# A change to a kernel

A Trainium2 kernel in raw Bass. Each change is traced through the code before it is run; then its result is given, and at the end why.

## The inputs

From the reference program:

~~~python
kernel_name = 'mk_gnn_ffn_d2_gnn_r8_9377a1'
~~~

The reference program's inputs, by name, type and shape:

~~~text
x: float32 [6250, 256]
src: int32 [100000]
dst: int32 [100000]
edge_weight: float32 [100000]
L0_gnn_w_nbr: float32 [256, 256]
L0_gnn_w_own: float32 [256, 256]
L0_gnn_bias: float32 [256]
L0_ffn_Wr: float32 [256, 8]
L0_ffn_br: float32 [8]
L0_ffn_ln_g: float32 [8, 256]
L0_ffn_ln_b: float32 [8, 256]
L0_ffn_W1: float32 [8, 256, 1024]
L0_ffn_b1: float32 [8, 1024]
L0_ffn_W2: float32 [8, 1024, 256]
L0_ffn_b2: float32 [8, 256]
L1_gnn_W: float32 [3, 256, 256]
L1_gnn_b: float32 [3, 256]
L1_gnn_gamma: float32 [3, 256]
L1_gnn_beta: float32 [3, 256]
L1_ffn_W_fx: float32 [256, 512]
L1_ffn_b_fx: float32 [512]
L1_ffn_W_x: float32 [256, 512]
L1_ffn_b_x: float32 [512]
L1_ffn_W_slice: float32 [64, 64]
L1_ffn_b_slice: float32 [64]
L1_ffn_W_q: float32 [64, 64]
L1_ffn_W_k: float32 [64, 64]
L1_ffn_W_v: float32 [64, 64]
L1_ffn_W_out: float32 [512, 256]
L1_ffn_b_out: float32 [256]
L1_ffn_temperature: float32 [1, 8, 1, 1]
~~~

## The kernel

This version passes the check below. Parts that the changes do not touch are left out, as marked.

~~~python
from contextlib import ExitStack
import concourse.bass as bass
from concourse import mybir
P = 128
F32 = mybir.dt.float32
BF16 = mybir.dt.bfloat16
F32R = mybir.dt.float32r
U8 = mybir.dt.uint8
I32 = mybir.dt.int32
U32 = mybir.dt.uint32
ALU = mybir.AluOpType
ACT = mybir.ActivationFunctionType
# ... lines 13 to 22 left out
ET = -(-E // P)
# ... lines 24 to 37 left out
LOADS = 8
AW = D + 1
FAR = 1 << 27
NE = 8
HID = 1024
HJ = HID // P
BR = 2 * P
COLS = (2 * N + NE * (P - 1)) // P
SINGLES = NE + (COLS - NE) % 2
WHOLE = (COLS - SINGLES) // 2
NBLK = WHOLE + SINGLES
SLOTS = COLS * P
FIVE = WHOLE // SINGLES
LAYERS = 3
TPB = 2
LAG = 3
BATCHES = NB - LAG + 1
TAIL = NT - (NB - LAG) * TPB
HEADS = 8
DH = 64
GS = 64
PAIRS = HEADS // 2
PRM = KD + KD + HJ
G = 4
EG = -(-ET // G)
HOTS, LEAD = 8, 6
HEADS_W = HEADS * GS
GB, GP = 8, 2
LOW = P // 4
EP = -(-ET // GP)
RG = 16
MAXDEG = 48
CHAINS = 2
PC = 7
PT = NT // PC
AB, CV = 4, 3
ORDER = (0, 1, 2, 3, 4, 5, 6)
AHEAD_MM = 40
EARLY = (16, 44)
LATE = 56
PLACED = 1
SEEN, SHIFTS, COUNTING = 48, 4, (4, 12, 19, 25)
SLACK = 12
LANES, DOUBTS, ASIDE = 6, 21, 5
SHIFT = 10
class Pass:
    def __init__(self, f, end, late, apart, ahead, lead):
        self.F, self.END, self.LATE = f, end, late
        self.AHEAD, self.LEAD = ahead, lead
        self.TD = 16 * f - 8
        self.GT = ET - self.TD
        self.GG = -(-self.GT // GB)
        self.MM, self.PIECES = f * NT, f * PT
        self.EACH = [landed(self.GT, self.GT, RG, x) for x in range(RG // Q)]
        out = [(t, 2, 16 * (t + 2) + 2 * GB) for t in range(f, NT - 2, 2)]
        taken = [at for _, _, at in out]
        for t in range(0, f, 2):
            n = min(2, f - t)
            at = self.bucket_done(t + n - 1) + late
            while min(abs(at - x) for x in taken) < apart:
                at += 1
            out.append((t, n, at))
            taken.append(at)
        self.GROUPS = sorted(out, key=lambda a: a[2]) + [(NT - 2, 2, ET + 2)]
        self.FIRST = [sum(n for _, n, _ in self.GROUPS[:k]) for k in range(len(self.GROUPS) + 1)]
        ats = [at for _, _, at in self.GROUPS]
        assert min(b - a for a, b in zip(ats, ats[1:])) >= apart
    def quota(self, s):
        if s >= self.END:
            return self.MM
        at = max(s - self.TD - self.LEAD + 1, 0)
        return min(self.MM, self.AHEAD + -(-at * (self.MM - self.AHEAD) // (self.END - self.TD - self.LEAD)))
    def bucket_done(self, i):
        return min(s for s in range(self.TD, ET) if self.quota(s) >= NT * (i + 1))
    def group_of(self, t):
        return next(k for k, (a, n, _) in enumerate(self.GROUPS) if a <= t < a + n)
    def tiles_of(self, h):
        return range(h * GB, min(h * GB + GB, self.GT))
    def rows_of(self, h):
        return -(-len(self.tiles_of(h)) // GP) * LOW
# ... lines 118 to 124 stand in the diff
GGM = -(-GM // GB)
PIECES = WIDE.PIECES
BUCKET = 20
CELLS = P * NT * P
assert CELLS <= 1 << BUCKET
MOVED = 32
LT, TURN = 19, 4
RINGED = {1: FN + 1, 2: FN + 1, 3: FN}
RELOADED = FN + 1
assert LT == FN - TURN and RELOADED % 2 == 0
PARTS = [(c, a, z) for c in ORDER for a, z in ((0, 3), (3, 5), (5, 7))]
def slot(l, t):
    return LT + t % TURN if t < RINGED[l] else t
def earlier(l):
    done = [PASSES[j] for j in range(1, l)]
    return (sum(p.GT for p in done), sum(p.GG for p in done), sum(p.PIECES for p in done), sum(p.F for p in done))
def build(nc, ins, out, dram):
    with ExitStack() as top:
        def sb(name, shape, dt=F32, ctx=top):
            return ctx.enter_context(nc.sbuf_tensor(name, shape, dt))
        def pb(name, ctx, shape=(P, 512), dt=F32):
            return ctx.enter_context(nc.psum_tensor(name, list(shape), dt))
        def sem(name):
            return top.enter_context(nc.semaphore(name))
        def here():
            return -(-nc.sbuf_base // 32) * 32
        c = dict(ident=sb("ident", [P, P]), eps=sb("eps", [P, 1]), valid=sb("valid", [P, NT]), acc_at=here(), ACC=sb("ACC", [P, NT + 1, AW]),
                 mvx=sb("mvx", [P, NT, 2]), rsx=sb("rsx", [P, NT]))
        with ExitStack() as g:
            c.update(
                lane=sb("lane", [P, P], F32, g), x_at=here(), X=sb("X", [P, NT, D], F32, g),
                ones_row=sb("ones_row", [P, NT], F32, g),
                src_at=here(), step_src=sb("step_src", [P, STEPS + R], I32, g), step_dst=sb("step_dst", [P, STEPS + AHEAD], F32, g),
                step_w=sb("step_w", [P, STEPS], F32, g), step_off=sb("step_off", [P, STEPS], I32, g),
                dinv=sb("dinv", [P, NT], F32, g), apart=sb("apart", [P, 1], I32, g),
                mask=sb("mask", [P, 2, EG], F32, g), step_low=sb("step_low", [P, GM], F32, g), target=sb("target", [P, GGM], F32, g),
                mv=sb("mv", [P, NT, 2], F32, g), rs=sb("rs", [P, NT], F32, g),
            )
            c["ring"] = gather_ring(dram["table"], sem)
            c.update(s_clear=sem("a_clear"), s_x2=sem("a_x2"), s_hd=sem("a_hd"),
                     s_moved=[sem(f"a_moved{k}") for k in range(NG)])
            c["moe_at"] = here()
            moe = dict(
                wt=sb("moe_w", [P, 2, NT], F32, g), pos=sb("moe_pos", [P, 2, NT], I32, g), inv=sb("moe_inv", [P, COLS], I32, g),
                put=sb("moe_put", [P, COLS], I32, g),
                expert=sb("moe_expert", [P, NBLK], I32, g), top=sb("moe_top", [P, NT, 2], F32, g),
                idx=sb("moe_idx", [P, NT, 2], U32, g), prm=sb("moe_prm", [P, NE, PRM], F32, g),
            )
            prologue(nc, ins, dram, c, sb, pb, sem)
            c["place_at"] = here()
            d = dict(place=sb("place_d", [P, TD], I32, g), one=sb("one_d", [P, TD], U8, g), s_ed=sem("d_ed"), s_ix=sem("d_ix"),
                     s_acc=[sem(f"d_acc{k}") for k in range(CHAINS)])
            apart = nc.values_load(c["apart"][0:1, 0:1], min_val=0, max_val=1,
                                   skip_runtime_bounds_check_because="it is the minimum of 1 and a count")
            with nc.If(apart > 0):
                general_lists(nc, ins, dram, c, sb, pb)
            first_steps(nc, ins, dram, c, moe, d, sb, pb, sem)
            mixture(nc, ins, dram, c, moe, d, sb, pb, sem)
            convolutions(nc, ins, out, dram, c, moe, d, sb, pb, sem)
def prologue(nc, ins, dram, c, sb, pb, sem):
    with ExitStack() as ctx:
        xn = sb("xn_a", [P, 4 * TG, D], F32, ctx)
        zero = sb("zero_a", [P, D], F32, ctx)
        stat = sb("stat_a", [P, TG, 6], F32, ctx)
        sd = sb("sd_a", [P, NT], F32, ctx)
        src_t = sb("src_t", [P, EC, P], I32, ctx)
        dst_t = sb("dst_t", [P, EC, P], I32, ctx)
        w_t = sb("w_t", [P, EC, P], F32, ctx)
        src_f = sb("src_f", [P, EC, P], F32, ctx)
        dst_f = sb("dst_f", [P, EC, P], F32, ctx)
        dcol = sb("dcol", [P, EC * P], F32, ctx)
        lane_i = sb("lane_i_a", [P, 2, ET], I32, ctx)
        low_i = dst_t[:, :, :].rearrange("p c e -> p (c e)")
        turned_d, turned_s = (t[:, :, :].rearrange("p c e -> p (c e)") for t in (dst_f, src_f))
        pairs, wide = turned_d[:, 0:EP], turned_s[:, 0:EP - 1]
        aside = turned_s[:, EP:EP + TD - TM]
        base = turned_d[:, EP:EP + 2 * GGM].rearrange("p (k g) -> p k g", k=2)
        now_i = sb("now_i", [FL, FW + 2], I32, ctx)
        falls = sb("falls", [FL, FW], F32, ctx)
        deg_i = sb("deg_i", [P, 2, TD], I32, ctx)
# ... lines 205 to 445 left out
    pos_i, number, cnt, tot, off, before, now, stage, pW, pC, dst_i, ones = (t[k] for k in (
        "pos_i", "number", "cnt", "tot", "off", "before", "now", "stage", "pW", "pC", "dst_i", "ones"))
# ... lines 448 to 593 left out
def step_lists(nc, dram, c, sb, pb, own):
# ... lines 595 to 597 left out
    with ExitStack() as ctx:
# ... lines 599 to 694 left out
        def _(pe):
# ... lines 696 to 698 left out
            for k in range(EC):
                pe.wait_ge(s_sel, k + 1)
                for q, lst in enumerate((src_f, dst_f, w_f, tile_f)):
# ... lines 702 to 846 left out
def add_group(c, v, bank, g, off, width):
    acc = c["ACC"][:, :, :].rearrange("p t d -> p (t d)")
    for k, lanes in enumerate((acc[:, 0:NT * AW], acc[:, AW:(NT + 1) * AW])):
# ... lines 850 to 1334 left out
        before = sb("before", [P, P], F32, ctx)
# ... lines 1336 to 1781 left out
def convolutions(nc, ins, out, dram, c, moe, d, sb, pb, sem):
    with ExitStack() as ctx:
# ... lines 1784 to 1823 left out
        with nc.Else():
            with ExitStack() as own:
                b.update(z=sb("z_h", [P, 2, D], F32, own), xin=sb("xin_h", [P, 2, D], F32, own),
                         xt=sb("xt_h", [P, 2, D], F32, own))
                d.update(rows=sb("rows_h", [P, RG, D], F32, own), hot=sb("hot_h", [P, 2 * GB, LOW], F32, own),
                         mid=c["step_off"][:, 256:256 + 2 * D].bitcast(F32).rearrange("p (k d) -> p k d", k=2), spread=place,
                         piece=[nc.alloc_sbuf_tensor_at(f"piece_h{k}", [P, PC, P], U8, offset=at) for k, at in enumerate(
# ... lines 1831 to 1926 left out
def combine(nc, ins, dram, c, moe, d, b, e, q, bank, sb, sem):
    w, vec, xin, xt, pT, pM = b["w"], b["vec"], b["xin"], b["xt"], b["pT"], b["pM"]
    with ExitStack() as ctx:
# ... lines 1930 to 1938 left out
        def _(sp):
# ... lines 1940 to 1948 left out
            for k, name in enumerate(("L1_gnn_b", "L1_gnn_gamma", "L1_gnn_beta")):
# ... lines 1950 to 2079 left out
def fold_sync(sp, ins, e, f):
# ... lines 2081 to 2083 left out
    for n, name in enumerate(("L1_ffn_W_slice", "L1_ffn_W_q", "L1_ffn_W_k", "L1_ffn_W_v")):
# ... lines 2085 to 2195 left out
                    v.scalar_tensor_tensor(out=z[:, u, :], in0=z[:, u, :], scalar=rs[:, u:u + 1], in1=row(2, l),
                                           op0=ALU.mult, op1=ALU.add).then_inc(q["z3"], 1)
            with v.Fori(1, LAYERS) as l:
                steps_vector(nc, c, r, v, b["pS"], D, l)
                v.wait_ge(r["s_add"], (l + 1) * STEPS + OH)
                settle(v)
                with v.Fori(0, NG) as g:
                    v.wait_ge(q["xin"], l * NT + g * TG)
                    epilogue(l - 1, g)
            steps_vector(nc, c, r, v, b["pS"], D, LAYERS)
            v.wait_ge(r["s_add"], (LAYERS + 1) * STEPS + OH)
            v.wait_ge(c["s_x2"], 16 * NG + 16)
            with v.Fori(0, NG) as g:
                epilogue(LAYERS - 1, g)
                v.wait_ge(q["z3"], (LAYERS - 1) * NT + g * TG + TG)
                for u in range(TG):
                    t = g * TG + u
                    v.scalar_tensor_tensor(out=c["ACC"][:, t, 0:D], in0=z[:, u, :], scalar=0.0, in1=c["X"][:, t, :],
                                           op0=ALU.max, op1=ALU.add).then_inc(q["zz"], 1)
                result_moments(v, c, b, q, g * TG, TG)
def layers_hybrid(nc, ins, dram, c, b, d, e, q):
    z, vec, xin, xt, stat, mv, sd, rs = (b[k] for k in ("z", "vec", "xin", "xt", "stat", "mv", "sd", "rs"))
    bank = d["bank"]
    pD = bank[6:8]
    pT, pM = ([bank[k][:, 0:D], bank[k][:, D:2 * D]] for k in (4, 5))
    pL, pU = bank[4], bank[5]
    pS = [bank[k][:, a * D:(a + 1) * D] for k in (1, 3) for a in range(2)]
    r = c["ring"]
    tables = [dram["table"], dram["table1"], dram["table2"]]
    BEFORE = [landed(ET, ET, R, x) for x in range(RG // Q)]
    TAB = 16 * NG
    TILES = len(WIDE.GROUPS)
    assert all(len(p.GROUPS) == TILES for p in PASSES.values())
    PIECED = sum(p.PIECES for p in PASSES.values())
    LAST_OF = NARROW.GROUPS
    FLUSH = ET - 3
    TURNS, LOGITS, WEIGHTS = 12, 14, 29
    BEHIND = {1: 6, 2: 6, LAYERS: 8}
    SOFTMAX, SUMMED, NEXT = 24, 29, 6
    def dinv(t):
        return c["dinv"][:, t:t + 1]
    def sums_bank(l, m):
        return bank[0 if l == LAYERS else m % 2]
    def lanes_bank(l, m):
        return bank[2 if l == LAYERS else 2 + m % 2]
    def landed_before(l, x):
        return BEFORE[x] + sum(PASSES[j].EACH[x] for j in range(1, l))
    def used(l, s):
        return earlier(l)[2] + PASSES[l].quota(s) // PC
    def piece_of(n):
        l = next(j for j in PASSES if n < earlier(j + 1)[2])
        return n - earlier(l)[2]
    def turned_by(s):
        return sum(1 for _, _, at in LAST_OF if at + TURNS < s)
    def weighed_by(s):
        return sum(1 for _, n, at in LAST_OF for u in range(n) if at + WEIGHTS + NEXT * u <= s)
    def un_of(k, u):
        return e["un"][k % 2 * 2 + u]
    def weights_view(a):
        return a.rearrange("(p t) n -> p t n", p=P)
    def group_at(l, t):
        return PASSES[l].GROUPS[PASSES[l].group_of(t)][2]
    def parted():
        out = {}
        for l in range(1, LAYERS):
            p, steps = PASSES[l], []
            for j, g in enumerate(ORDER):
                at = min(s for s in range(p.TD, ET) if p.quota(s) >= p.MM - (PT - 1 - j) * PC) + 2
                ready = max(group_at(l, t) + (16 if t < RELOADED else 13) + BEHIND[l] for t in range(g * PC, g * PC + PC))
                steps.append(max([at, ready] + [x + 3 for x in steps[-1:]]))
            out[l] = [x + k for x in steps for k in range(3)]
        return out
    SPLIT = parted()
    NP = len(PARTS)
    both = d["parts"]
    def part(k):
        g, a, z = PARTS[k]
        return g * PC + a, g * PC + z
    BACK = [k for k in range(NP) if part(k)[0] < RELOADED]
    assert all(part(k)[1] <= RELOADED for k in BACK)
# ... lines 2276 to 2281 stand in the diff
    def nth_back(l, k):
        return (l - 1) * len(BACK) + BACK.index(k)
    FINAL, BACKED = (RAW[x][1] + 16 * len(range(x, LOADED, 3)) for x in (1, 2))
    def part_of(t):
        return next(k for k in range(NP) if part(k)[0] <= t < part(k)[1])
    def stored(l, t):
        return TAB + 16 * (TILES * (l - 1) + PASSES[l].group_of(t) + 1)
    FINALS = [k for k, (t, _, _) in enumerate(LAST_OF) if t < FN]
    def converted(l, s):
        return min(used(l, s - 1 - BEHIND[l]) + CV, PIECED)
    with nc.Block() as block:
        @block.sync
        def _(sp):
            def piece(n):
                i, k = piece_of(n) // PT, ORDER[n % PT]
                if n >= AB:
                    sp.wait_ge(d["s_conv"], n - AB + 1)
                sp.dma_start(d["piece"][n % AB][:, :, :], dense_piece(dram, i, k)).then_inc(d["s_piece"][n % AB], 16)
            def store(l, k):
                t, n, _ = PASSES[l].GROUPS[k]
                table = tables[l].rearrange("(t p) d -> p t d", p=P)
                sp.wait_ge(q["h"], l * NT + PASSES[l].FIRST[k + 1])
                sp.wait_ge(q["tab"], TAB + 16 * (TILES * (l - 1) + k))
                x = slot(l, t)
                sp.dma_start(table[:, t:t + n, :], c["ACC"][:, x:x + n, 0:D]).then_inc(q["tab"], 16)
            def rows_back(l, k):
                a, z = part(k)
                table = tables[l].rearrange("(t p) d -> p t d", p=P)
                sp.wait_ge(d["s_used"], earlier(l + 1)[2] - PT + 1 + k // 3)
                sp.wait_ge(q["tab"], max(stored(l, t) for t in range(a, z)))
                n = nth_back(l, k)
                if n >= 3:
                    sp.wait_ge(*back(n - 3))
                sp.dma_start(both.place(a, z), table[:, a:z, :]).then_inc(back(n)[0], 16)
                if l == LAYERS - 1 and a <= FN < z:
                    sp.wait_ge(*back(LOADED - 4))
                    sp.dma_start(c["ACC"][:, FN, 0:D], table[:, FN, :]).then_inc(back(LOADED - 1)[0], 16)
            def final(k):
                t, n, _ = LAST_OF[k]
                sp.wait_ge(q["zz"], 3 * NARROW.FIRST[k] + n)
                sp.wait_ge(d["s_final"], FINAL + 16 * FINALS.index(k))
                x = slot(LAYERS, t)
                sp.dma_start(dram["x2"].rearrange("(p t) d -> p t d", p=P)[:, t:t + n, :], c["ACC"][:, x:x + n, 0:D]).then_inc(d["s_final"], 16)
            def finals_back():
                sp.wait_ge(d["s_final"], FINAL + 16 * len(FINALS))
                sp.wait_ge(e["s_un"], NARROW.FIRST[FINALS[-1] + 1])
                sp.dma_start(c["ACC"][:, 0:FN, 0:D], dram["x2"].rearrange("(p t) d -> p t d", p=P)[:, 0:FN, :]).then_inc(d["s_back"], 16)
            def residual(k):
                t, n, _ = LAST_OF[k]
                if k >= 2:
                    sp.wait_ge(q["zz"], 3 * NARROW.FIRST[k - 1])
                sp.wait_ge(c["s_x2"], 16 * (NG + k))
                sp.dma_start((xin, xt)[k % 2][:, 0:n, :], dram["x2"].rearrange("(p t) d -> p t d", p=P)[:, t:t + n, :]).then_inc(c["s_x2"], 16)
            def weights(k):
                t, n, _ = LAST_OF[k]
                for u in range(n):
                    o = NARROW.FIRST[k] + u
                    sp.wait_ge(e["s_swt"], o + 1)
                    sp.wait_ge(e["s_kept"], 16 * o)
                    sp.dma_start(weights_view(dram["sw"])[:, t + u, :], e["stage"][o % 2]).then_inc(e["s_kept"], 16)
            loaded = 0
            for l, p in PASSES.items():
                for s in range(p.TD, ET):
                    while loaded < min(used(l, s - 1 - BEHIND[l]) + AB + CV - 1 if s > p.TD else earlier(l)[2] + AB, PIECED):
                        piece(loaded)
                        loaded += 1
                    for k, (t, n, at) in enumerate(p.GROUPS):
                        if l < LAYERS and s == at + 14 + BEHIND[l]:
                            store(l, k)
                        if l == LAYERS and s == at - 12:
                            if k == 0:
                                sp.wait_ge(q["M"], LAYERS * NT + 1)
                            residual(k)
                        if l == LAYERS and s == at + 12 and k in FINALS:
                            final(k)
                        if l == LAYERS and s == at + WEIGHTS + 10:
                            weights(k)
                    for k in BACK:
                        if l < LAYERS and s == SPLIT[l][k]:
                            rows_back(l, k)
                if l < LAYERS:
                    for k, (t, n, at) in enumerate(p.GROUPS):
# ... lines 2364 to 2368 left out
            for k, (_, _, at) in enumerate(LAST_OF):
# ... lines 2370 to 2386 left out
        def _(pe):
# ... lines 2388 to 2454 left out
            def node_turns(k):
                _, n, _ = LAST_OF[k]
                pe.wait_ge(e["s_un"], NARROW.FIRST[k] + n)
# ... lines 2458 to 2464 left out
            def node_logits(k, u):
                o = NARROW.FIRST[k] + u
# ... lines 2467 to 2471 left out
            def node_weights(k, u):
                o = NARROW.FIRST[k] + u
# ... lines 2474 to 2482 left out
            def sliced(s):
                for k, (_, n, at) in enumerate(LAST_OF):
# ... lines 2485 to 2492 left out
            for l, p in PASSES.items():
# ... lines 2494 to 2496 left out
                for i in range(p.GT):
# ... lines 2498 to 2503 left out
                    if l < LAYERS:
                        for k, (_, _, at) in enumerate(p.GROUPS):
# ... lines 2506 to 2512 left out
                if l < LAYERS:
                    for k, (_, _, at) in enumerate(p.GROUPS):
# ... lines 2515 to 2525 left out
        def _(act):
# ... lines 2527 to 2566 left out
            for l in range(1, LAYERS):
                p = PASSES[l]
                for s in range(p.TD, ET + 30):
                    for k, (_, _, at) in enumerate(p.GROUPS):
# ... lines 2571 to 2578 left out
                    for k in range(NP):
                        if s == FIRSTS[l][k]:
                            first_parts(l, k)
                    conversions(converted(l, min(s, ET)))
            def result_root(k):
                t, n, _ = LAST_OF[k]
                act.wait_ge(q["zz"], 3 * NARROW.FIRST[k + 1])
                act.wait_ge(e["s_rsx"], k)
                act.activation(e["sdx"][:, 0:n], c["mvx"][:, t:t + n, 1], ACT.Sqrt, bias=c["eps"][:, 0:1]).then_inc(e["s_sdx"], 1)
            def turned(k):
                _, n, _ = LAST_OF[k]
                act.wait_ge(e["s_T"], k + 1)
                act.activation(e["ut"][:, 0:n, :].rearrange("p u d -> p (u d)"), pU[:, 0:n * D], ACT.Copy).then_inc(e["s_ut"], 1)
            def exponentials(k, u):
                act.wait_ge(e["s_sub"], NARROW.FIRST[k] + u + 1)
                act.activation(e["zs"][:, u, :], e["zs"][:, u, :], ACT.Exp).then_inc(e["s_exp"], 1)
            def turned_weights(k, u):
                o = NARROW.FIRST[k] + u
                act.wait_ge(e["s_W"], o + 1)
                if o >= 2:
                    act.wait_ge(e["s_kept"], 16 * (o - 1))
                act.activation(e["stage"][o % 2], pU[:, :], ACT.Copy).then_inc(e["s_swt"], 1)
            for s in range(NARROW.TD, ET + WEIGHTS + 18):
                for k, (_, n, at) in enumerate(LAST_OF):
                    if s == at + 3:
                        root(LAYERS, k)
                    if s == at + 12:
                        result_root(k)
                    if s == at + TURNS + 8:
                        turned(k)
                    for u in range(n):
                        if s == at + SOFTMAX + 2 + NEXT * u:
                            exponentials(k, u)
                        if s == at + WEIGHTS + 8 + NEXT * u:
                            turned_weights(k, u)
                conversions(converted(LAYERS, min(s, ET)))
        @block.vector
        def _(v):
            def row(k, l):
                return vec[:, k, l - 1, :]
            def hots(l, h):
                tiles = PASSES[l].tiles_of(h)
                n, x = len(tiles), PASSES[l].TD - TM + tiles[0]
                v.tensor_tensor(d["hot"][:, h % 2 * GB:h % 2 * GB + n, :],
                                c["lane"][:, 0:LOW].rearrange("p (o l) -> p o l", o=1).to_broadcast([P, n, LOW]),
                                c["step_low"][:, x:x + n].rearrange("p (t o) -> p t o", o=1).to_broadcast([P, n, LOW]),
                                ALU.is_equal).then_inc(r["s_hot"], n)
            def kept(l, h):
                p = PASSES[l]
                m, k, x = earlier(l)[1] + h, p.rows_of(h), (p.TD - TM) // GB + h
                v.wait_ge(r["s_mm"], ET + m + 1)
                v.tensor_scalar(d["spread"][:, m % 2, :], c["lane"][:, :], c["target"][:, x:x + 1], None, ALU.is_equal)
                v.tensor_copy(d["mid"][0:k, m % 2, :], sums_bank(l, m)[0:k, 0:D]).then_inc(d["s_mid"], 1)
            offs, rested = {}, [0]
            def added(l, h):
                m, g = earlier(l)[1] + h, PASSES[l].TD // G + GB // G * h
                if h % 4 == 0:
                    loaded = bucket_offsets(nc, c, g, min(LOADS, EG - g))
                    offs.update({h + k: loaded[GB // G * k] for k in range(4) if GB // G * k < len(loaded)})
                v.wait_ge(d["s_spread"], m + 1)
                v.wait_ge(r["s_add"], 2 * (EG + m))
                if rested[0]:
                    v.wait_ge(d["s_third"], rested[0])
                if l == LAYERS and h == 0:
                    v.wait_ge(*back(LOADED - 1))
                add_group(c, v, lanes_bank(l, m), g, offs[h], D)
            def dense_sum(l, i):
                o = earlier(l)[3] + i
                v.wait_ge(d["s_used"], PT * (o + 1))
                if i < RINGED[l]:
                    if i < TURN:
                        v.wait_ge(q["tab"], TAB + 16 * TILES * (l - 1))
                    elif l < LAYERS:
                        v.wait_ge(q["tab"], stored(l, i - TURN))
                    else:
                        v.wait_ge(d["s_final"], FINAL + 16 * (FINALS.index(NARROW.group_of(i - TURN)) + 1))
                    v.tensor_reduce(c["ACC"][:, slot(l, i), 0:D], pD[o % 2][:, :].rearrange("p (k d) -> p d k", k=2), AX.X, ALU.add).then_inc(d["s_sum"], 2)
                else:
                    v.tensor_tensor(c["ACC"][:, i, 0:D], pD[o % 2][:, D:2 * D], c["ACC"][:, i, 0:D], ALU.add).then_inc(d["s_sum"], 1)
                    v.wait_ge(d["s_sum"], 2 * o + 1)
                    v.tensor_tensor(c["ACC"][:, i, 0:D], pD[o % 2][:, 0:D], c["ACC"][:, i, 0:D], ALU.add).then_inc(d["s_sum"], 1)
            def second_parts(l, k):
                a, z = part(k)
                if l == 0:
                    v.wait_ge(c["s_hd"], PARTS[k][0] + 1)
                else:
                    v.wait_ge(d["s_first"], 1 + (l - 1) * NP + k + 1)
                rows = both.place(a, z) if l > 0 and k in BACK else c["ACC"][:, a:z, 0:D]
                v.tensor_tensor(both.seconds(a, z), rows, both.firsts(a, z).bitcast(F32), ALU.subtract).then_inc(d["s_third"], 1)
# ... lines 2668 to 2676 stand in the diff
                t, n, at = p.GROUPS[k]
                v.wait_ge(r["s_add"], 2 * (EG + earlier(l)[1] + (p.GG if at >= ET else (at - p.TD) // GB - 1)))
                if t < p.F:
                    v.wait_ge(d["s_sum"], 2 * (earlier(l)[3] + t + n))
                if l < LAYERS:
                    v.wait_ge(q["xin"], l * NT + p.FIRST[k])
                for u in range(n):
                    v.scalar_tensor_tensor(out=z[:, u, :], in0=c["ACC"][:, slot(l, t + u), 0:D], scalar=dinv(t + u),
                                           in1=row(0, l), op0=ALU.mult, op1=ALU.add).then_inc(q["z"], 1)
            def stats(l, k):
                _, n, _ = PASSES[l].GROUPS[k]
                v.wait_ge(q["z"], (l - 1) * NT + PASSES[l].FIRST[k] + n)
                if l == LAYERS and k > 0:
                    v.wait_ge(q["zz"], 3 * PASSES[l].FIRST[k])
                for u in range(n):
                    v.bn_stats(stat[:, u, :], z[:, u, :]).then_inc(q["stat"], 1)
            def aggregates(l, k):
                _, n, _ = PASSES[l].GROUPS[k]
                v.wait_ge(q["stat"], l * NT + PASSES[l].FIRST[k] + n)
                for u in range(n):
                    v.bn_aggr(mv[:, u, :], stat[:, u, :]).then_inc(q["mv"], 1)
            def deviations(l, k):
                _, n, _ = PASSES[l].GROUPS[k]
                v.wait_ge(q["sd"], NG + (l - 1) * TILES + k + 1)
                v.reciprocal(rs[:, 0:n], sd[:, 0:n]).then_inc(q["rs"], 1)
            def gains(l, k):
                _, n, _ = PASSES[l].GROUPS[k]
                for u in range(n):
                    v.scalar_tensor_tensor(out=z[:, u, :], in0=z[:, u, :], scalar=mv[:, u, 0:1], in1=row(1, l),
                                           op0=ALU.subtract, op1=ALU.mult).then_inc(q["z2"], 1)
            def shifts(l, k):
                _, n, _ = PASSES[l].GROUPS[k]
                v.wait_ge(q["rs"], NG + (l - 1) * TILES + k + 1)
                v.wait_ge(q["z2"], (l - 1) * NT + PASSES[l].FIRST[k] + n)
                for u in range(n):
                    v.scalar_tensor_tensor(out=z[:, u, :], in0=z[:, u, :], scalar=rs[:, u:u + 1], in1=row(2, l),
                                           op0=ALU.mult, op1=ALU.add).then_inc(q["z3"], 1)
            def results(l, k):
                t, n, _ = PASSES[l].GROUPS[k]
                v.wait_ge(q["z3"], (l - 1) * NT + PASSES[l].FIRST[k] + n)
                v.wait_ge(c["s_x2"], 16 * (NG + k + 1))
                for u in range(n):
                    v.scalar_tensor_tensor(out=c["ACC"][:, slot(l, t + u), 0:D], in0=z[:, u, :], scalar=0.0, in1=(xin, xt)[k % 2][:, u, :],
                                           op0=ALU.max, op1=ALU.add).then_inc(q["zz"], 1)
            def result_stats(l, k):
                t, n, _ = PASSES[l].GROUPS[k]
                v.wait_ge(q["zz"], PASSES[l].FIRST[k] * 3 + n)
                for u in range(n):
                    v.bn_stats(stat[:, u, :], c["ACC"][:, slot(l, t + u), 0:D]).then_inc(q["zz"], 1)
            def result_moments(l, k):
                t, n, _ = PASSES[l].GROUPS[k]
                v.wait_ge(q["zz"], PASSES[l].FIRST[k] * 3 + 2 * n)
                for u in range(n):
                    v.bn_aggr(c["mvx"][:, t + u, :], stat[:, u, :]).then_inc(q["zz"], 1)
            def nodes(l, k, u):
                if u == 0:
                    sums(l, k)
                elif u == 1:
                    stats(l, k)
                elif u == 2:
                    aggregates(l, k)
                elif u == 5:
                    deviations(l, k)
                elif u == 6:
                    gains(l, k)
                elif u == 7:
                    shifts(l, k)
                elif u == 9 and l == LAYERS:
                    results(l, k)
                elif u == 10 and l == LAYERS:
                    result_stats(l, k)
                elif u == 11 and l == LAYERS:
                    result_moments(l, k)
                elif u == 13 and l == LAYERS:
                    result_deviations(k)
                elif u == 14 and l == LAYERS:
                    normalised(k)
                elif l == LAYERS:
                    for x in range(PASSES[l].GROUPS[k][1]):
                        softmax(k, x, u - NEXT * x)
# ... lines 2757 to 2760 left out
            def normalised(k):
                t, n, _ = LAST_OF[k]
                v.wait_ge(e["s_rsx"], k + 1)
                if k >= 2:
                    v.wait_ge(e["s_S"], NARROW.FIRST[k - 1] + 1)
# ... lines 2766 to 2768 left out
            def softmax(k, x, u):
                o, t = NARROW.FIRST[k] + x, LAST_OF[k][0] + x
# ... lines 2771 to 2789 left out
                elif u == SUMMED + 2:
                    v.wait_ge(e["s_inv"], o + (2 if t == NT - 1 else 1))
                    v.wait_ge(e["s_S"], NARROW.FIRST[k] + 1)
# ... lines 2793 to 2797 left out
            for l, p in PASSES.items():
# ... lines 2799 to 2803 left out
                for i in range(p.GT + 2):
# ... lines 2805 to 2815 left out
                    for k, (_, _, at) in enumerate(p.GROUPS):
# ... lines 2817 to 2823 left out
                for s in range(ET + 2, ET + 2 + (28 if l < LAYERS else SUMMED + 10)):
                    for k, (_, _, at) in enumerate(p.GROUPS):
# ... lines 2826 to 3084 left out
def project(nc, out, dram, c, e, bank, s_kept, sem):
# ... lines 3086 to 3088 left out
    with nc.Block() as block:
# ... lines 3090 to 3105 left out
        def _(pe):
            for k, (first, end) in enumerate(SPANS):
# ... lines 3108 to 3150 left out
~~~

## The check

Each version is built for the chip and then run in the instruction-level simulator with its race detector on. The run must end, and the outputs must be finite and agree with the reference within bounds. A version can fail by a data race, a semaphore race, a deadlock, NaN or inf, wrong values, a read of memory that it has not written, or a refusal by the build. The simulator fills memory that was never written with NaN and refuses most reads of bytes that still belong to an earlier tile.

## Change 1, to the kernel above

~~~diff
--- before.py
+++ after.py
@@ -118,7 +118,7 @@
 def landed(k, tiles, ring, x):
     return sum(1 for i in range(min(tiles, k // Q * Q + Q)) if i % ring // Q == x)
 WIDE, NARROW = Pass(27, 752, 7, 10, AHEAD_MM, 0), Pass(23, 728, 10, 14, AHEAD_MM, 0)
-PASSES = {1: Pass(27, 752, 7, 10, 0, 9), 2: WIDE, 3: NARROW}
+PASSES = {1: Pass(27, 752, 7, 10, 0, 5), 2: WIDE, 3: NARROW}
 F, TD, FN, TM = WIDE.F, WIDE.TD, NARROW.F, NARROW.TD
 ED = TD * P
 GM = ET - TM
@@ -2276,6 +2276,7 @@
     FIRSTS = {l: [max(x + (3 if n in BACK else 0) - n for n, x in enumerate(SPLIT[l][:k + 1])) + k for k in range(NP)] for l in SPLIT}
     LOADED = 2 * len(BACK) + 1
     RAW = [(d["s_raw"], 0), (d["s_final"], MOVED), (d["s_back"], 3 * 16)]
+    SECONDS = {l: [x + 1 if x < ET - 20 else max(x + 1, ET + 9 + k) for k, x in enumerate(FIRSTS[l])] for l in FIRSTS}
     def back(n):
         s, base = RAW[n % 3]
         return s, base + 16 * (n // 3 + 1)
@@ -2668,9 +2669,9 @@
                 rested[0] = l * NP + k + 1
             def parts(l, s):
                 for k in range(NP):
-                    if l == 1 and s == PASSES[l].TD + k:
+                    if l == 1 and s == PASSES[l].TD + k // 2:
                         second_parts(0, k)
-                    if l < LAYERS and s == FIRSTS[l][k] + 1:
+                    if l < LAYERS and s == SECONDS[l][k]:
                         second_parts(l, k)
             def sums(l, k):
                 p = PASSES[l]
~~~

### Trace

1. The diff, hunk by hunk.
   - `PASSES[1]` becomes `Pass(27, 752, 7, 10, 0, 5)`: LEAD falls from 9 to 5. It touches `quota`, `bucket_done`, `GROUPS`, `FIRST`, and through them `SPLIT`, `FIRSTS`, `used`, `converted`.
   - A new table `SECONDS` is built from `FIRSTS` and `ET`.
   - In `parts`, the layer-0 calls move from step `TD + k` to `TD + k // 2`; the later ones move from `FIRSTS[l][k] + 1` to `SECONDS[l][k]`. Touched: `both.seconds`, `s_third`, `rested`, `s_hd`, `s_first`.

2. LEAD in numbers. F = 27 gives TD = 16*27 - 8 = 424, END = 752, MM = 27*NT. With AHEAD = 0, `at = max(s - 424 - LEAD + 1, 0)` and the quota is ceil(at*MM/(328 - LEAD)). Before: the first nonzero quota is at s = 433, divisor 319. After: s = 429, divisor 323. At s = 751, at = 751 - 424 - 4 = 323, so the quota is MM exactly; from END on it is MM. The curve is consistent at both ends.

3. Do dense matmuls now start before layer-0 operands exist? NT = PC*PT = 49 if PT is 7; NP = 21 parts. Before, seconds ran at 424..444, one per step. After, k // 2 puts them at 424..434, two per step. The first seven-tile chunk needs parts 0, 1, 2: finished at step 425 rather than 426. The rate after is 1323/323, about 4.1 per step, so chunk 2 begins about 1.7 steps after chunk 1 and chunk 7 about 10 steps in, near 439. Vector has part 20 at 434. Old: chunk 7 near 433 + 42/4.15 = 443, part 20 at 444. The new arrangement is ahead by a few steps.

4. Does PE wait on `s_third`? PE's dense lines are left out. What depends on emission order is a deadlock: vector at step s waits PE progress of about step s. `added` waits `s_spread` and `s_add`, and `dense_sum` waits `s_used`; with seconds issued earlier, PE is not held longer by these.

5. Does the doubled layer-0 rate block on something late? `second_parts(0,k)` waits `s_hd >= PARTS[k][0] + 1`; who raises it is in left-out code, but it concerns layer-0 tables, not layer-1 PE steps, going by the name and by its l == 0 use. It reads `c["ACC"][:, a:z, 0:D]` and `both.firsts`. Ordering by that wait is unchanged per part.

6. Counts on `s_third`. `rested[0] = l * NP + k + 1` needs calls in order k within l and all of l before l + 1. Layer 0: k // 2 is nondecreasing and the loop runs k ascending, so order holds. Layer 1: is `SECONDS` nondecreasing? FIRSTS values: running maximum plus k, so strictly rising. For x < ET - 20 the value is x + 1; afterwards max(x + 1, ET + 9 + k), also strictly rising, and above any x + 1 of the first kind. Each k fires once if s reaches the value.

7. Does s reach it? For l < LAYERS the tail loop is `range(ET + 2, ET + 30)`, last s = ET + 29. The delayed value for k = 20 is ET + 29 if `FIRSTS[20]` is at most ET + 28. That fits exactly. ACT's loop runs to ET + 29 for FIRSTS, so a late FIRSTS of ET + 29 would give ET + 30; old code had the same x + 1 bound, so FIRSTS[20] was at most ET + 28. With LEAD 5 it depends on GROUPS: the last group at ET + 2 gives ready = ET + 2 + 13 + 6 = ET + 21 for the tile 47, 48 chunk, which is ORDER's last, parts 18, 19, 20. SPLIT there is ET + 21, 22, 23 (tiles 42..48 are not in BACK). FIRSTS with no +3: the running max of x - n is ET + 3, so FIRSTS = ET + 21..23 unless an earlier BACK part dominates. SECONDS for k = 18..20: max(ET + 22, ET + 27) = ET + 27, 28, 29. All reached.

8. Could delayed seconds meet a vector wait that needs them? Between ET - 19 and ET + 29 vector runs `nodes`, and the last dense tiles of layer l are complete at END = 752. Old seconds overwrite `both`; writing later relaxes that reuse. Could ACT's `first_parts` wait for an earlier `s_third`? Its body is unseen. `rows_back` waits only `s_used`, `tab`, `back(n - 3)` and, for one part, `back(LOADED - 4)`. The wait `back(n - 3)` orders loads only; `both.place` is the landing area, not shown to rotate. Each part has its own place by (a, z), apparently.

9. Does the delay starve layer 2? WIDE has AHEAD_MM = 40, so PE issues 40 matmuls at its TD, after vector's tail; all 21 parts are issued by then. GROUPS spacing: the assertion `>= apart` could fail with LEAD 5, since the loop avoids conflicts for f-tiles only; `at` is shifted until 10 from each taken, so only the (NT - 2) tail at ET + 2 could be near. Even groups end at bucket_done(26) + 7, below 760, and the piling is small. The count of GROUPS is unchanged, so `TILES` holds.

10. Ranking: no certain fault. The riskiest is the last seconds at ET + 29, closed by `range(ET + 2, ET + 2 + 28)`; next, unseen PE waits. The forecast is a pass.

Verdict before the run: it passes the check (chance of passing: 71 in 100).

### Result

The version passed the check. It also gave the right result on a Trainium2 chip.

## Why change 1 passed

A near version deadlocked:

~~~text
DeadlockException: Deadlock detected!
simulate(): machine quiescent with 6 timeline(s) still parked — deadlock:
  Core 0: PE waits for DVE, DVE waits for PE.
  The program has branches, so an instruction said to be still to come may never run.
  Core 0: PE is stuck at I-38326 (EventSemaphore, just before kernel.py:2423): h_third (Sem241) is 41 and must be >= 42. DVE I-49799 (TensorTensor, kernel.py:2668) would add 1, but comes 677 instructions after I-48385, where DVE is stuck; 19 more instructions would add to it.
[cut]
~~~

From that version to this one:

~~~diff
--- before.py
+++ after.py
@@ -2277,5 +2277,5 @@
     LOADED = 2 * len(BACK) + 1
     RAW = [(d["s_raw"], 0), (d["s_final"], MOVED), (d["s_back"], 3 * 16)]
-    SECONDS = {l: [x + 1 if x < ET - 20 else max(x + 1, ET + 10 + k) for k, x in enumerate(FIRSTS[l])] for l in FIRSTS}
+    SECONDS = {l: [x + 1 if x < ET - 20 else max(x + 1, ET + 9 + k) for k, x in enumerate(FIRSTS[l])] for l in FIRSTS}
     def back(n):
         s, base = RAW[n % 3]
~~~

The riskiest place is the end of the delay. `SECONDS` postpones the parts whose `FIRSTS` reach `ET - 20` or later, and Vector issues one only when `s == SECONDS[l][k]`. The post-layer loop for l < LAYERS is `range(ET + 2, ET + 2 + 28)`, whose last step is ET + 29. With 21 parts (k = 0..20), `ET + 9 + k` puts part 20 at ET + 29, the last step available, and `FIRSTS[20]` of about ET + 23 keeps `x + 1` below that. No part is dropped.

The near version used `ET + 10 + k`, so part 20 fell at ET + 30, outside the loop, and its `second_parts` was never issued. The message fits: `h_third` is 41, which is 21 parts of layer 0 plus 20 of layer 1, and PE needs 42. The next increments, one plus 19 more, make 20, likely layer 2's parts, again one short. The first of them sits 677 instructions beyond the point where DVE is stuck waiting for PE, so neither engine moves.

The rule comes from the code: a call selected by equality with a loop step must fall inside that loop, unless code after the loop issues it. The simulator's message confirms the count. The chip run also gave the right result.

The trace in hindsight. Step 7 decided it: "max(ET + 22, ET + 27) = ET + 27, 28, 29. All reached", against the 28-step tail. One number is false: step 9's "PE issues 40 matmuls at its TD". For WIDE, `at` is 1 at s = TD, so the quota is 40 + ceil(1283/328) = 44; nothing hangs on it.

Guesses: step 5 on who raises `s_hd`, step 8 on `both` and the unseen `first_parts`, step 9 on PE coming "after vector's tail" and on the piling of groups. Step 4 rested on left-out PE lines; the near message shows that PE does wait on `h_third`. The pass settles these doubts for the simulator, and the right result on the chip agrees.

To carry over. When a change delays calls that are selected by equality with a loop step, compute the step of the last call and compare it with the last value of the range that issues it; one step beyond drops the call and its semaphore increment.
